# A change to a kernel

A Trainium2 kernel in Tile for eight cores. Each change is traced through the code before it is run; then its result is given, and at the end why.

## The inputs

From the reference program:

~~~python
kernel_name = 'mk_decoder_preln_d1_seqx_r4_ddf99a'
~~~

The reference program's inputs, by name, type and shape, before any split over the cores:

~~~text
x: bfloat16 [16, 256, 256]
ctx_1024: bfloat16 [16, 256, 256]
L0_attn_w_qkv: bfloat16 [256, 768]
L0_attn_w_out: bfloat16 [256, 256]
L0_xattn_igate_kernel: bfloat16 [768, 4]
L0_xattn_igate_bias: bfloat16 [4]
L0_xattn_fgate_kernel: bfloat16 [768, 4]
L0_xattn_fgate_bias: bfloat16 [4]
L0_xattn_outnorm_scale: bfloat16 [256]
L0_ffn_centroids: bfloat16 [16, 256]
L0_ffn_expert_biases: bfloat16 [16]
L0_ffn_Wr: bfloat16 [16, 256, 256]
L0_ffn_br: bfloat16 [16, 256]
L0_ffn_Ws: bfloat16 [2, 256, 256]
L0_ffn_bs: bfloat16 [2, 256]
~~~

## The kernel

This version passes the check below. Parts that the changes do not touch are left out, as marked.

~~~python
import ml_dtypes
import numpy as np
import concourse.bass as bass
import concourse.tile as tile
from concourse import mybir
F32 = mybir.dt.float32
BF16 = mybir.dt.bfloat16
ALU = mybir.AluOpType
ACT = mybir.ActivationFunctionType
# ... lines 10 to 15 stand in the diff
        "x": (core, None, None),
        "ctx_1024": (core, None, None),
        "L0_ffn_Wr": (core, None, None),
    }
def _tables():
    inv = (1.0 / np.float32(10000.0) ** (np.arange(0, 16, 2, dtype=np.float32) / np.float32(16))).astype(np.float32)
    freqs = np.outer(np.arange(256, dtype=np.float32), inv).astype(np.float32)
    ct = np.repeat(np.cos(freqs), 2, axis=1)
    st = np.repeat(np.sin(freqs), 2, axis=1)
# ... lines 25 to 46 stand in the diff
    wqkv, wout = ins["L0_attn_w_qkv"], ins["L0_attn_w_out"]
    wig, big_, wfg, bfg = (ins["L0_xattn_igate_kernel"], ins["L0_xattn_igate_bias"], ins["L0_xattn_fgate_kernel"], ins["L0_xattn_fgate_bias"])
    osc = ins["L0_xattn_outnorm_scale"]
    cen, eb = ins["L0_ffn_centroids"], ins["L0_ffn_expert_biases"]
# ... lines 51 to 59 stand in the diff
        def sc_tile(shape=(P, 2, 512)):
            return PS.tile(list(shape), F32, name="sc", tag="sc", bufs=2)
        def tr_tile(shape, dt=BF16):
            return PS.tile(shape, dt, name="tr", tag="g", bufs=4)
        def mm_tile(shape):
            return PS.tile(shape, F32, name="mm", tag="g", bufs=4)
        x_sb = C.tile([P, 4, 256], BF16, name="x_sb")
        xv = x.rearrange("b (t p) d -> p (b t) d", p=P)
        nc.sync.dma_start(out=x_sb[:, 0:2, :], in_=xv[:, 0:2, :])
        wq_sb = C.tile([P, 2, 768], BF16, name="wq_sb")
        nc.scalar.dma_start(out=wq_sb[:], in_=wqkv.rearrange("(c p) n -> p c n", p=P))
        ca = C.tile([P, 256], BF16, name="ca")
        nc.sync.dma_start(out=ca[:], in_=d_ca[:])
        S.preload_act_table_set("natural_log_exp_and_others")
        cst = C.tile([P, 256], F32, name="cst")
        nc.sync.dma_start(out=cst[:], in_=d_cs[:])
        nc.sync.dma_start(out=x_sb[:, 2:4, :], in_=xv[:, 2:4, :])
        wr_sb = C.tile([P, 2, 2, 256], BF16, name="wr_sb")
# ... lines 78 to 89 stand in the diff
        gbrow = C.tile([1, 8], BF16, name="gbrow")
        nc.sync.dma_start(out=gbrow[:, 0:4], in_=bfg.rearrange("(o h) -> o h", o=1))
        nc.sync.dma_start(out=gbrow[:, 4:8], in_=big_.rearrange("(o h) -> o h", o=1))
        osc_row = C.tile([1, 256], BF16, name="osc_row")
        nc.sync.dma_start(out=osc_row[:], in_=osc.rearrange("(o d) -> o d", o=1))
        ws_sb = C.tile([P, 2, 2, 256], BF16, name="ws_sb")
        nc.sync.dma_start(out=ws_sb[:], in_=Ws.rearrange("e (c p) d -> p e c d", p=P))
# ... lines 97 to 102 left out
        bss = C.tile([2, 256], BF16, name="bss")
        nc.sync.dma_start(out=bss[:], in_=bs[:, :])
# ... lines 105 to 112 stand in the diff
        V.memset(one_c[:], 1.0)
        ones_row = C.tile([1, 256], BF16, name="ones_row")
# ... lines 115 to 131 stand in the diff
            G.memset(g4[:].rearrange("p b c -> p (b c)").bitcast(F32), 0.0)
            g4s.append(g4)
        m2f = []
        for t in range(4):
            m = C.tile([P, 8], F32, name=f"m2f{t}")
            G.memset(m[:], 3.0e38)
            m2f.append(m)
        def rstd_of(src_tiles, n, tag):
            mv = W.tile([P, n, 2], F32, name=f"mv{tag}", tag=f"mv{tag}")
            for i, s in enumerate(src_tiles):
                st = W.tile([P, 6], F32, name="bnst", tag="bnst", bufs=4)
# ... lines 143 to 145 left out
            S.activation(out=ln[:], in_=mv[:, :, 1], func=ACT.Ln, bias=eps[:])
            rs = W.tile([P, n], F32, name=f"rs{tag}", tag=f"rs{tag}")
            S.activation(out=rs[:], in_=ln[:], func=ACT.Exp, scale=-0.5)
            return mv, rs
        wrt_my = C.tile([P, 2, 2, 256], BF16, name="wrt_my")
        wrt = C.tile([P, 8, 1024], BF16, name="wrt")
        def wprep():
            for e in range(2):
                pt = tr_tile([P, 2, 256])
# ... lines 155 to 161 stand in the diff
                    wrt[:], wrt_my[:].rearrange("p e c o -> p (e c o)"), remote_sem=recv, repeat="R p f -> S p R f"
                )
                cc.wait_inc(recv, inc, acquire=[wrt[:]])
        wpad = C.tile([P, 2, 32, 32], BF16, name="wpad")
        wqh = wq_sb[:, :, 0:512].rearrange("p c (h d) -> p c h d", d=16)
        def pad_weights(hs, copy):
            copy(out=wpad[:, :, hs, 0:16], in_=wqh[:, :, hs, :])
            for r in range(2):
                copy(out=wpad[:, :, hs, 16 + r : 32 : 2], in_=wqh[:, :, hs, 1 - r : 16 : 2])
        xnT = C.tile([P, 2, 512], BF16, name="xnT")
        kT = C.tile([P, 4, 512], BF16, name="kT")
        qT1 = C.tile([P, 4, 512], BF16, name="qT1")
        x1 = C.tile([P, 4, 256], F32, name="x1")
        x2 = C.tile([P, 4, 256], F32, name="x2")
        oscb = C.tile([P, 256], BF16, name="oscb")
        ctxT = C.tile([P, 2, 512], BF16, name="ctxT")
        wsT = C.tile([P, 2, 256], BF16, name="wsT")
        cenT = C.tile([P, 2, 16], BF16, name="cenT")
        wg8 = C.tile([P, 4, 8], BF16, name="wg8")
        def front_ln(b):
            Ts = (2 * b, 2 * b + 1)
            mv, rs = rstd_of([x_sb[:, t, :] for t in Ts], 2, "a")
            pt = tr_tile([P, 2, 256])
            for i, t in enumerate(Ts):
                xn = W.tile([P, 256], BF16, name="xn", tag="xn", bufs=2)
                V.tensor_scalar(out=xn[:], in0=x_sb[:, t, :], scalar1=mv[:, i, 0:1], scalar2=rs[:, i : i + 1], op0=ALU.subtract, op1=ALU.mult)
                for c in range(2):
                    T.transpose(pt[:, c, i * 128 : i * 128 + 128], xn[:, c * 128 : c * 128 + 128], ident)
            S.copy(out=xnT[:, :, b * 256 : b * 256 + 256], in_=pt[:])
        def front_qkv(b):
            Ts = (2 * b, 2 * b + 1)
# ... lines 193 to 221 stand in the diff
            V.memset(mneg[:].rearrange("p a b c -> p (a b c)").bitcast(F32), 0.0)
            for g in range(4):
                for jp in range(2):
                    ps = sc_tile()
                    for jj in range(2):
                        j = 2 * jp + jj
                        r = slice(32 * j, 32 * j + 32)
                        T.matmul(ps[:, jj, 0:128], lhsT=qT1[r, g, o : o + 128], rhs=kT[r, g, o : o + 128], start=True, stop=False, skip_group_check=True)
                        T.matmul(ps[:, jj, 128:384], lhsT=qT1[r, g, o + 128 : o + 256], rhs=kT[r, g, o : o + 256], start=False, stop=False, skip_group_check=True)
                    for jj in range(2):
                        dst = ps[:, jj, 0:512].rearrange("p (a m) -> p a m", a=2)[:, :, 0:128]
                        T.matmul(dst, lhsT=ident, rhs=mnat2, start=False, stop=True, skip_group_check=True)
                    h = 4 * g + 2 * jp
                    V.tensor_reduce(out=mneg[:, 0, 0, h : h + 2], in_=ps[:, :, 0:128], axis=AX.X, op=ALU.max, negate=True)
                    V.tensor_reduce(out=mneg[:, 1, 0, h : h + 2], in_=ps[:, :, 128:384], axis=AX.X, op=ALU.max, negate=True)
            V.tensor_copy(out=mneg[:, :, 1:4, 0:16], in_=mneg[:, :, 0:1, 0:16].to_broadcast([P, 2, 3, 16]))
            pt = tr_tile([P, 256])
            for i in range(2):
                T.transpose(pt[:, i * 128 : i * 128 + 128], mneg[:, i].rearrange("p a c -> p (a c)"), ident)
# ... lines 241 to 299 stand in the diff
            V.tensor_reduce(out=mx[:, 0:1], in_=rr, axis=AX.X, op=ALU.max)
            V.tensor_reduce(out=mx[:, 1:2], in_=rr, axis=AX.X, op=ALU.min)
            pm = tr_tile([1, 2, 128])
            for k in range(2):
                T.transpose(pm[:, k, :], mx[:, k : k + 1], ident)
            m2 = W.tile([1, 2], F32, name="m2", tag="m2")
            V.tensor_reduce(out=m2[:, 0:1], in_=pm[:, 0, :], axis=AX.X, op=ALU.max)
            V.tensor_reduce(out=m2[:, 1:2], in_=pm[:, 1, :], axis=AX.X, op=ALU.min)
            lo = W.tile([1, 1], F32, name="lo", tag="lo")
            V.tensor_scalar(out=lo[:], in0=m2[:, 1:2], scalar1=1e-25, scalar2=None, op0=ALU.is_lt)
# ... lines 310 to 343 stand in the diff
            V.tensor_copy(out=cenT[:], in_=pt[:])
        qTs = [C.tile([P, 2, 256], BF16, name=f"mq{b}") for b in range(2)]
        def mlstm_q(b):
            Ts = (2 * b, 2 * b + 1)
            mv, rs = rstd_of([x1[:, t, :] for t in Ts], 2, "b")
            pt = tr_tile([P, 2, 256])
            for i, t in enumerate(Ts):
                xn = W.tile([P, 256], BF16, name="xn", tag="xn", bufs=2)
                V.tensor_scalar(out=xn[:], in0=x1[:, t, :], scalar1=mv[:, i, 0:1], scalar2=rs[:, i : i + 1], op0=ALU.subtract, op1=ALU.mult)
# ... lines 353 to 442 stand in the diff
            V.tensor_tensor(out=ss[:], in0=ss[:], in1=r[:], op=ALU.mult)
            V.tensor_tensor(out=ss[:], in0=ss[:], in1=r[:], op=ALU.mult)
            S.activation(out=ss[:], in_=ss[:], func=ACT.Ln, scale=1.0 / 64, bias=eps[:])
# ... lines 446 to 455 stand in the diff
        osb = C.tile([P, 4, 256], BF16, name="osb")
        oall = C.tile([P, 4, 8, 256], BF16, name="oall")
        def moe(t):
            mv, rs = rstd_of([x2[:, t, :]], 1, "c")
            ub = W.tile([P, 256], BF16, name="ub", tag="ub")
            V.tensor_scalar(out=ub[:], in0=x2[:, t, :], scalar1=mv[:, 0, 0:1], scalar2=rs[:], op0=ALU.subtract, op1=ALU.mult)
            s1 = W.tile([P, 2], F32, name="s1", tag="s1")
            G.tensor_scalar(out=s1[:, 0:1], in0=rs[:], scalar1=1.0, scalar2=None, op0=ALU.add)
            G.tensor_tensor(out=s1[:, 1:2], in0=rs[:], in1=mv[:, 0, 0:1], op=ALU.mult)
            xu = W.tile([P, 256], F32, name="xu", tag="xu")
            G.tensor_scalar(out=xu[:], in0=x2[:, t, :], scalar1=s1[:, 0:1], scalar2=s1[:, 1:2], op0=ALU.mult, op1=ALU.subtract)
            pt = tr_tile([P, 2, 128])
# ... lines 468 to 476 left out
            sc = W.tile([P, 16], F32, name="scr", tag="scr")
# ... lines 478 to 495 left out
            po = mm_tile([P, 256])
# ... lines 497 to 500 left out
            for k in range(2):
# ... lines 502 to 516 left out
                for e8 in range(8):
                    e_ = 8 * k + e8
                    for c in range(2):
                        off = (e_ % 2) * 512 + c * 256
                        T.matmul(po[:], lhsT=gu[:, e8, c, :], rhs=wrt[:, e_ // 2, off : off + 256], start=False, stop=e_ == 15 and c == 1)
            V.tensor_tensor(out=osb[:, t, :], in0=po[:], in1=xu[:], op=ALU.add)
        def gather(t):
            with tc.collective(replica_groups=[list(range(8))], shared_outs=[oall[:, t]], sems=1) as cc:
                (recv,) = cc.sems
                inc = cc.remote_dma_broadcast_einops(oall[:, t], osb[:, t, :], remote_sem=recv, repeat="R p f -> S p R f")
                cc.wait_inc(recv, inc, acquire=[oall[:, t]])
            b, i = divmod(t, 2)
            ov = out.rearrange("(r b) (t p) d -> t b p r d", b=2, p=P)
            nc.sync.dma_start(out=ov[i, b], in_=oall[:, t])
# ... lines 531 to 557 stand in the diff
~~~

## The check

Each version is built for the chip and then run in the instruction-level simulator with its race detector on. The run must end, and the outputs must be finite and agree with the reference within bounds. A version can fail by a data race, a semaphore race, a deadlock, NaN or inf, wrong values, a read of memory that it has not written, or a refusal by the build. The simulator fills memory that was never written with NaN and refuses most reads of bytes that still belong to an earlier tile. Tile gives a tile its slot at its first write; tiles of one tag take their slots in the order in which the code first writes them, while other ready work may be reordered; a deadlock over slots is found when the kernel is built.

## Change 1, to the kernel above

~~~diff
--- before.py
+++ after.py
@@ -10,6 +10,7 @@
 AX = mybir.AxisListType
 P = 128
 BIG = 1.0e30
+NWARM = 10
 def input_shard_spec():
     core = ("core_a", "core_b", "hbm")
     return {
@@ -25,22 +26,20 @@
     st[:, 0::2] *= -1.0
     cs = np.tile(np.concatenate([ct.T, st.T], axis=0), (4, 1))
     i = np.arange(128)
-    nid = np.zeros((128, 4), np.float32)
-    nid[:4] = -np.eye(4)
     ntri = np.where(i[:, None] <= i[None, :], -1.0, 0.0)
-    ff = np.concatenate([ntri, -np.ones((128, 128)), nid], axis=1).astype(np.float32)
+    nid = -np.eye(8, dtype=np.float32)
     ident = np.eye(128, dtype=np.float32)
     perm = ((i[:, None] // 32 == i[None, :] // 32) & (i[:, None] % 16 == i[None, :] % 16)).astype(np.float32)
     mnat = np.where(i[None, :] <= i[:, None], 0.0, -BIG)
     mtr = np.where(i[None, :] >= i[:, None], 0.0, -BIG)
-    hcol = np.zeros((128, 4), np.float32)
-    for h in range(4):
+    hcol = np.zeros((128, 8), np.float32)
+    for h in range(8):
         for j in range(2):
             hcol[32 * j + h, h] = 1.0
     cenb = ident - (i[:, None] // 64 == i[None, :] // 64) / 64.0
     ca = np.concatenate([ident, perm], axis=1).astype(ml_dtypes.bfloat16)
-    cb = np.concatenate([mnat, mnat, mtr, mtr, cenb, hcol], axis=1).astype(ml_dtypes.bfloat16)
-    return cs.astype(np.float32), ff, ca, cb
+    cb = np.concatenate([mnat, mnat, mtr, mtr, cenb, ntri, -np.ones((128, 128)), hcol], axis=1).astype(ml_dtypes.bfloat16)
+    return cs.astype(np.float32), nid, ca, cb
 def kernel(tc, ins, outs):
     nc = tc.nc
     x, ctx = ins["x"], ins["ctx_1024"]
@@ -51,9 +50,9 @@
     Wr, br, Ws, bs = ins["L0_ffn_Wr"], ins["L0_ffn_br"], ins["L0_ffn_Ws"], ins["L0_ffn_bs"]
     out = outs[0]
     V, S, G, T = nc.vector, nc.scalar, nc.gpsimd, nc.tensor
-    cs_np, ff_np, ca_np, cb_np = _tables()
+    cs_np, nid_np, ca_np, cb_np = _tables()
     d_cs = nc.inline_tensor(cs_np, name="c_cs")
-    d_ff = nc.inline_tensor(ff_np, name="c_ff")
+    d_nid = nc.inline_tensor(nid_np, name="c_nid")
     d_ca = nc.inline_tensor(ca_np, name="c_ca")
     d_cb = nc.inline_tensor(cb_np, name="c_cb")
     with tc.sbuf_pool(name="cst", bufs=1) as C, tc.sbuf_pool(name="wk", bufs=2) as W, tc.psum_pool(name="ps", bufs=2) as PS:
@@ -78,12 +77,12 @@
         nc.sync.dma_start(out=wr_sb[:], in_=Wr.rearrange("e (c p) d -> p e c d", p=P))
         ctx_sb = C.tile([P, 4, 256], BF16, name="ctx_sb")
         nc.sync.dma_start(out=ctx_sb[:], in_=ctx.rearrange("b (t p) d -> p (b t) d", p=P))
-        cb = C.tile([P, 644], BF16, name="cb")
+        cb = C.tile([P, 904], BF16, name="cb")
         nc.sync.dma_start(out=cb[:], in_=d_cb[:])
         wo_sb = C.tile([P, 2, 256], BF16, name="wo_sb")
         nc.sync.dma_start(out=wo_sb[:], in_=wout.rearrange("(c p) n -> p c n", p=P))
-        ff = C.tile([P, 260], F32, name="ff")
-        nc.sync.dma_start(out=ff[:], in_=d_ff[:])
+        nid8 = C.tile([8, 8], F32, name="nid8")
+        nc.sync.dma_start(out=nid8[:], in_=d_nid[:])
         wg_sb = C.tile([P, 6, 2, 4], BF16, name="wg_sb")
         nc.sync.dma_start(out=wg_sb[:, :, 0, :], in_=wfg.rearrange("(c p) n -> p c n", p=P))
         nc.sync.dma_start(out=wg_sb[:, :, 1, :], in_=wig.rearrange("(c p) n -> p c n", p=P))
@@ -105,8 +104,8 @@
         ident, perm = ca[:, 0:128], ca[:, 128:256]
         mnat2 = cb[:, 0:256].rearrange("p (a m) -> p a m", a=2)
         mtr2 = cb[:, 256:512].rearrange("p (a m) -> p a m", a=2)
-        cenb, hcol = cb[:, 512:640], cb[:, 640:644]
-        ntri, nones, nid4 = ff[:, 0:128], ff[:, 128:256], ff[0:4, 256:260]
+        cenb, hcol = cb[:, 512:640], cb[:, 896:904]
+        ntri2, ntri, nones = cb[:, 640:896], cb[:, 640:768], cb[:, 768:896]
         eps = C.tile([P, 1], F32, name="eps")
         V.memset(eps[:], 1e-5)
         one_c = C.tile([P, 1], F32, name="one_c")
@@ -115,17 +114,28 @@
         G.memset(ones_row[:], 1.0)
         half_row = C.tile([2, 128], BF16, name="half_row")
         G.memset(half_row[:], 0.5)
-        onesf = C.tile([4, 256], F32, name="onesf")
+        onesf = C.tile([8, 256], F32, name="onesf")
         G.memset(onesf[:], 1.0)
         vaug = C.tile([P, 4, 16, 17], BF16, name="vaug")
         G.memset(vaug[:, :, :, 16:17], 1.0)
-        vc = C.tile([P, 4, 4, 65], BF16, name="vc")
-        G.memset(vc[:, :, :, 64:65], 1.0)
-        mrow = []
-        for b in range(2):
-            mr = C.tile([P, 256], BF16, name=f"mrow{b}")
-            G.memset(mr[:].bitcast(F32), 0.0)
-            mrow.append(mr)
+        vc = C.tile([P, 4, 4, 64], BF16, name="vc")
+        ones_col = C.tile([P, 1], BF16, name="ones_col")
+        V.memset(ones_col[:], 1.0)
+        mr = C.tile([P, 256], BF16, name="mr")
+        G.memset(mr[:].bitcast(F32), 0.0)
+        lfh = C.tile([P, 2, 20], BF16, name="lfh")
+        G.memset(lfh[:].rearrange("p a b -> p (a b)").bitcast(F32), 0.0)
+        lfl = C.tile([P, 2, 20], BF16, name="lfl")
+        G.memset(lfl[:].rearrange("p a b -> p (a b)").bitcast(F32), 0.0)
+        wgi = C.tile([P, 4, 2, 8], BF16, name="wgi")
+        G.memset(wgi[:].rearrange("p a b c -> p (a b c)").bitcast(F32), 0.0)
+        gbi = C.tile([1, 2, 8], BF16, name="gbi")
+        G.memset(gbi[:].rearrange("p a b -> p (a b)").bitcast(F32), 0.0)
+        junk = C.tile([P, 512], BF16, name="junk")
+        V.memset(junk[:].bitcast(F32), 0.0)
+        pw = mm_tile([P, 512])
+        for k in range(NWARM):
+            T.matmul(pw[:], lhsT=junk[:, 0:128], rhs=junk[:], start=True, stop=True)
         g4s, ngs = [], []
         for t in range(4):
             g4 = C.tile([P, 4, 32], BF16, name=f"g4{t}")
@@ -155,7 +165,7 @@
                 for dc in range(2):
                     for oc in range(2):
                         T.transpose(pt[:, dc, oc * 128 : oc * 128 + 128], wr_sb[:, e, oc, dc * 128 : dc * 128 + 128], ident)
-                S.copy(out=wrt_my[:, e, :, :], in_=pt[:])
+                V.tensor_copy(out=wrt_my[:, e, :, :], in_=pt[:])
             with tc.collective(replica_groups=[list(range(8))], shared_outs=[wrt[:]], sems=1) as cc:
                 (recv,) = cc.sems
                 inc = cc.remote_dma_broadcast_einops(
@@ -193,29 +203,32 @@
             o = b * 256
             qcs = W.tile([P, 4, 256], BF16, name="qcs", tag="qcs")
             csb = cst[:].unsqueeze(1).to_broadcast([P, 2, 256])
-            for hb, dst in ((16, kT[:, :, o : o + 256]), (0, qcs[:])):
-                pp = sc_tile((P, 4, 256))
-                for g2 in range(2):
-                    for g in (2 * g2, 2 * g2 + 1):
+            for g2 in range(2):
+                gs = slice(2 * g2, 2 * g2 + 2)
+                for hb, dst in ((0, qcs[:, gs, :]), (16, kT[:, gs, o : o + 256])):
+                    pp = mm_tile([P, 2, 256])
+                    for k in range(2):
+                        h0 = hb + 8 * g2 + 4 * k
                         for c in range(2):
                             T.matmul(
-                                pp[:, g, :],
-                                lhsT=wpad[:, c, hb + 4 * g : hb + 4 * g + 4, :].rearrange("p h d -> p (h d)"),
+                                pp[:, k, :],
+                                lhsT=wpad[:, c, h0 : h0 + 4, :].rearrange("p h d -> p (h d)"),
                                 rhs=xnT[:, c, o : o + 256],
                                 start=c == 0,
                                 stop=c == 1,
                             )
-                    V.tensor_tensor(out=dst[:, 2 * g2 : 2 * g2 + 2, :], in0=pp[:, 2 * g2 : 2 * g2 + 2, :], in1=csb, op=ALU.mult)
+                    V.tensor_tensor(out=dst, in0=pp[:], in1=csb, op=ALU.mult)
             for g2 in range(2):
                 pr = mm_tile([P, 2, 256])
                 for k in range(2):
                     T.matmul(pr[:, k, :], lhsT=perm, rhs=qcs[:, 2 * g2 + k, :], start=True, stop=True)
                 S.copy(out=qT1[:, 2 * g2 : 2 * g2 + 2, o : o + 256], in_=pr[:])
-            pv = mm_tile([P, 2, 256])
-            for i, t in enumerate(Ts):
-                for c in range(2):
-                    T.matmul(pv[:, i, :], lhsT=xnT[:, c, t * 128 : t * 128 + 128], rhs=wq_sb[:, c, 512:768], start=c == 0, stop=c == 1)
-            S.copy(out=vaug[:, Ts[0] : Ts[0] + 2, :, 0:16], in_=pv[:].rearrange("p i (h d) -> p i h d", d=16))
+                if g2 == 0:
+                    pv = mm_tile([P, 2, 256])
+                    for i, t in enumerate(Ts):
+                        for c in range(2):
+                            T.matmul(pv[:, i, :], lhsT=xnT[:, c, t * 128 : t * 128 + 128], rhs=wq_sb[:, c, 512:768], start=c == 0, stop=c == 1)
+                    S.copy(out=vaug[:, Ts[0] : Ts[0] + 2, :, 0:16], in_=pv[:].rearrange("p i (h d) -> p i h d", d=16))
         def true_max(b):
             o = b * 256
             mneg = W.tile([P, 2, 4, 32], BF16, name="mneg", tag="mneg", bufs=1)
@@ -241,59 +254,75 @@
             mT = W.tile([P, 256], BF16, name="mT", tag="mT", bufs=1)
             V.tensor_copy(out=mT[:], in_=pt[:])
             return mT
-        def attn_group(b, g, oacc, mT):
+        def scores(b, s_, mT=None):
+            o = b * 256
+            g, jp = divmod(s_, 2)
+            ps = sc_tile()
+            for jj in range(2):
+                j = 2 * jp + jj
+                h = 4 * g + j
+                r = slice(32 * j, 32 * j + 32)
+                last = mT is None
+                kw = {} if last else {"skip_group_check": True}
+                T.matmul(ps[:, jj, 0:256], lhsT=kT[r, g, o : o + 128], rhs=qT1[r, g, o : o + 256], start=True, stop=last, **kw)
+                T.matmul(ps[:, jj, 256:384], lhsT=kT[r, g, o + 128 : o + 256], rhs=qT1[r, g, o + 128 : o + 256], start=last, stop=last, **kw)
+                if not last:
+                    one_h = ident[r, 32 * j + h : 32 * j + h + 1].to_broadcast([32, 128])
+                    T.matmul(ps[:, jj, 0:256], lhsT=one_h, rhs=mT[r, :], start=False, stop=False, skip_group_check=True)
+                    T.matmul(ps[:, jj, 256:384], lhsT=one_h, rhs=mT[r, 128:256], start=False, stop=True, skip_group_check=True)
+            return ps
+        def probs(ps):
+            pT = W.tile([P, 2, 512], BF16, name="pT", tag="pT", bufs=4)
+            S.activation(out=pT[:, :, 0:384], in_=ps[:, :, 0:384], func=ACT.Exp, scale=0.25)
+            dg = pT[:].rearrange("p j (a m) -> p j a m", a=2)[:, :, :, 0:128]
+            G.affine_select(out=dg, in_=dg, pattern=[[0, 2], [0, 2], [1, 128]], compare_op=ALU.is_ge, fill=0.0, base=0, channel_multiplier=-1)
+            return pT
+        ria = [C.tile([P, 2, 16], F32, name=f"ria{b}") for b in range(2)]
+        oaccs, ons = {}, {}
+        def pv_step(b, s_, pT):
             t0, t1_ = 2 * b, 2 * b + 1
-            o = b * 256
-            pss = []
-            for jp in range(2):
-                ps = sc_tile()
-                for jj in range(2):
-                    j = 2 * jp + jj
-                    h = 4 * g + j
-                    r = slice(32 * j, 32 * j + 32)
-                    last = mT is None
-                    kw = {} if last else {"skip_group_check": True}
-                    T.matmul(ps[:, jj, 0:256], lhsT=kT[r, g, o : o + 128], rhs=qT1[r, g, o : o + 256], start=True, stop=last, **kw)
-                    T.matmul(ps[:, jj, 256:384], lhsT=kT[r, g, o + 128 : o + 256], rhs=qT1[r, g, o + 128 : o + 256], start=last, stop=last, **kw)
-                    if not last:
-                        one_h = ident[r, 32 * j + h : 32 * j + h + 1].to_broadcast([32, 128])
-                        T.matmul(ps[:, jj, 0:256], lhsT=one_h, rhs=mT[r, :], start=False, stop=False, skip_group_check=True)
-                        T.matmul(ps[:, jj, 256:384], lhsT=one_h, rhs=mT[r, 128:256], start=False, stop=True, skip_group_check=True)
-                pss.append(ps)
-            for jp in range(2):
-                ps = pss[jp]
-                pT = W.tile([P, 2, 512], BF16, name="pT", tag="pT", bufs=4)
-                S.activation(out=pT[:, :, 0:384], in_=ps[:, :, 0:384], func=ACT.Exp, scale=0.25)
-                dg = pT[:].rearrange("p j (a m) -> p j a m", a=2)[:, :, :, 0:128]
-                G.affine_select(out=dg, in_=dg, pattern=[[0, 2], [0, 2], [1, 128]], compare_op=ALU.is_ge, fill=0.0, base=0, channel_multiplier=-1)
-                for jj in range(2):
-                    h = 4 * g + 2 * jp + jj
-                    hh = h % 8
-                    T.matmul(oacc[:, 0, hh, :], lhsT=pT[:, jj, 0:128], rhs=vaug[:, t0, h, :], start=True, stop=True)
-                    T.matmul(oacc[:, 1, hh, :], lhsT=pT[:, jj, 128:256], rhs=vaug[:, t0, h, :], start=True, stop=False)
-                    T.matmul(oacc[:, 1, hh, :], lhsT=pT[:, jj, 256:384], rhs=vaug[:, t1_, h, :], start=False, stop=True)
-        ria = [C.tile([P, 2, 16], F32, name=f"ria{b}") for b in range(2)]
-        def attn(b, mT=None):
-            Ts = (2 * b, 2 * b + 1)
-            on = W.tile([P, 2, 16, 16], BF16, name="on", tag="on")
-            for half in range(2):
-                oacc = mm_tile([P, 2, 8, 17])
-                for gg in range(2):
-                    attn_group(b, 2 * half + gg, oacc, mT)
+            if s_ % 4 == 0:
+                oaccs[b] = mm_tile([P, 2, 8, 17])
+            if s_ == 0:
+                ons[b] = W.tile([P, 2, 16, 16], BF16, name="on", tag="on")
+            oacc = oaccs[b]
+            for jj in range(2):
+                h = 2 * s_ + jj
+                hh = h % 8
+                T.matmul(oacc[:, 0, hh, :], lhsT=pT[:, jj, 0:128], rhs=vaug[:, t0, h, :], start=True, stop=True)
+                T.matmul(oacc[:, 1, hh, :], lhsT=pT[:, jj, 128:256], rhs=vaug[:, t0, h, :], start=True, stop=False)
+                T.matmul(oacc[:, 1, hh, :], lhsT=pT[:, jj, 256:384], rhs=vaug[:, t1_, h, :], start=False, stop=True)
+            if s_ % 4 == 3:
+                half = s_ // 4
                 hs = slice(8 * half, 8 * half + 8)
                 ri = ria[b][:, :, hs]
                 V.reciprocal(out=ri, in_=oacc[:, :, :, 16])
-                V.tensor_tensor(out=on[:, :, hs, :], in0=oacc[:, :, :, 0:16], in1=ri.unsqueeze(3).to_broadcast([P, 2, 8, 16]), op=ALU.mult)
-            for i, t in enumerate(Ts):
-                pt = tr_tile([P, 2, 128])
-                for c in range(2):
-                    T.transpose(pt[:, c, :], on[:, i, 8 * c : 8 * c + 8, :].rearrange("p h d -> p (h d)"), ident)
-                oT = W.tile([P, 2, 128], BF16, name="oT", tag="oT")
-                S.copy(out=oT[:], in_=pt[:])
-                pa = mm_tile([P, 256])
-                for c in range(2):
-                    T.matmul(pa[:], lhsT=oT[:, c, :], rhs=wo_sb[:, c, :], start=c == 0, stop=c == 1)
-                V.tensor_tensor(out=x1[:, t, :], in0=pa[:], in1=x_sb[:, t, :], op=ALU.add)
+                V.tensor_tensor(out=ons[b][:, :, hs, :], in0=oacc[:, :, :, 0:16], in1=ri.unsqueeze(3).to_broadcast([P, 2, 8, 16]), op=ALU.mult)
+        oTs = {}
+        def out_tr(b, i):
+            t = 2 * b + i
+            pt = tr_tile([P, 2, 128])
+            for c in range(2):
+                T.transpose(pt[:, c, :], ons[b][:, i, 8 * c : 8 * c + 8, :].rearrange("p h d -> p (h d)"), ident)
+            oTs[t] = W.tile([P, 2, 128], BF16, name="oT", tag="oT", bufs=4)
+            if b == 0:
+                V.tensor_copy(out=oTs[t][:], in_=pt[:])
+            else:
+                S.copy(out=oTs[t][:], in_=pt[:])
+        def out_proj(b, i):
+            t = 2 * b + i
+            pa = mm_tile([P, 256])
+            for c in range(2):
+                T.matmul(pa[:], lhsT=oTs[t][:, c, :], rhs=wo_sb[:, c, :], start=c == 0, stop=c == 1)
+            V.tensor_tensor(out=x1[:, t, :], in0=pa[:], in1=x_sb[:, t, :], op=ALU.add)
+        def redo(b):
+            mT = true_max(b)
+            for s_ in range(8):
+                pv_step(b, s_, probs(scores(b, s_, mT)))
+            for i in range(2):
+                out_tr(b, i)
+                out_proj(b, i)
+            mlstm_q(b)
         def unsafe_flag(b):
             mx = W.tile([P, 2], BF16, name="mx", tag="mx")
             rr = ria[b][:].rearrange("p a h -> p (a h)")
@@ -310,34 +339,37 @@
             fl = W.tile([1, 1], mybir.dt.int32, name="fl", tag="fl")
             V.scalar_tensor_tensor(out=fl[:], in0=m2[:, 0:1], scalar=1e15, in1=lo[:], op0=ALU.is_gt, op1=ALU.max)
             return fl
-        def prep_a():
-            for b in range(2):
-                pt = tr_tile([P, 2, 256])
-                for i in range(2):
-                    for c in range(2):
-                        T.transpose(pt[:, c, i * 128 : i * 128 + 128], ctx_sb[:, 2 * b + i, c * 128 : c * 128 + 128], ident)
-                S.copy(out=ctxT[:, :, b * 256 : b * 256 + 256], in_=pt[:])
+        def prep_ctxT(b):
+            pt = tr_tile([P, 2, 256])
+            for i in range(2):
+                for c in range(2):
+                    T.transpose(pt[:, c, i * 128 : i * 128 + 128], ctx_sb[:, 2 * b + i, c * 128 : c * 128 + 128], ident)
+            V.tensor_copy(out=ctxT[:, :, b * 256 : b * 256 + 256], in_=pt[:])
+        def prep_vc(b):
+            pv = mm_tile([P, 2, 256])
+            for i in range(2):
+                for c in range(2):
+                    tk = slice((2 * b + i) * 128, (2 * b + i) * 128 + 128)
+                    T.matmul(pv[:, i, c * 128 : c * 128 + 128], lhsT=ctxT[:, c, tk], rhs=cenb, start=True, stop=True)
+            V.tensor_copy(out=vc[:, 2 * b : 2 * b + 2, :, :], in_=pv[:].rearrange("p i (h d) -> p i h d", d=64))
+        def prep_gw():
             wgv = wg_sb[:].rearrange("p c g h -> p c (g h)")
             G.tensor_scalar(out=wg8[:, 0:2], in0=wgv[:, 0:2], scalar1=8.0, scalar2=None, op0=ALU.mult)
             G.tensor_tensor(out=wg8[:, 2:4], in0=wgv[:, 2:4], in1=wgv[:, 4:6], op=ALU.add)
             for b in range(2):
-                pv = mm_tile([P, 2, 256])
-                for i in range(2):
-                    for c in range(2):
-                        tk = slice((2 * b + i) * 128, (2 * b + i) * 128 + 128)
-                        T.matmul(pv[:, i, c * 128 : c * 128 + 128], lhsT=ctxT[:, c, tk], rhs=cenb, start=True, stop=True)
-                S.copy(out=vc[:, 2 * b : 2 * b + 2, :, 0:64], in_=pv[:].rearrange("p i (h d) -> p i h d", d=64))
+                G.tensor_copy(out=wgi[:, :, b, 4 * b : 4 * b + 4], in_=wg8[:, :, 4:8])
+                G.tensor_copy(out=gbi[:, b, 4 * b : 4 * b + 4], in_=gbrow[:, 4:8])
+            G.tensor_tensor(out=wsm[:], in0=ws_sb[:, 0], in1=ws_sb[:, 1], op=ALU.add)
+        wsm = C.tile([P, 2, 256], BF16, name="wsm")
         def prep_b():
             po = mm_tile([P, 256])
             T.matmul(po[:], lhsT=ones_row[:, 0:128], rhs=osc_row[:], start=True, stop=True)
-            S.copy(out=oscb[:], in_=po[:])
-            wsm = W.tile([P, 2, 256], BF16, name="wsm", tag="wsm", bufs=1)
-            G.tensor_tensor(out=wsm[:], in0=ws_sb[:, 0], in1=ws_sb[:, 1], op=ALU.add)
+            V.tensor_copy(out=oscb[:], in_=po[:])
             pt = tr_tile([P, 2, 256])
             for dc in range(2):
                 for oc in range(2):
                     T.transpose(pt[:, dc, oc * 128 : oc * 128 + 128], wsm[:, oc, dc * 128 : dc * 128 + 128], ident)
-            S.mul(out=wsT[:], in_=pt[:], mul=0.5)
+            V.tensor_scalar(out=wsT[:], in0=pt[:], scalar1=0.5, scalar2=None, op0=ALU.mult)
             pt = tr_tile([P, 2, 16])
             for c in range(2):
                 T.transpose(pt[:, c, :], cen_sb[:, c * 128 : c * 128 + 128], ident[0:16, 0:16])
@@ -353,90 +385,120 @@
                 for c in range(2):
                     T.transpose(pt[:, c, i * 128 : i * 128 + 128], xn[:, c * 128 : c * 128 + 128], ident)
             S.mul(out=qTs[b][:], in_=pt[:], mul=0.125)
+        gt = {}
+        def gates_ctx():
+            gt["pf"] = mm_tile([P, 4, 8])
+            gt["prow"] = mm_tile([8, 256])
+            pf, prow = gt["pf"], gt["prow"]
+            for t in range(4):
+                T.matmul(pf[:, t, :], lhsT=ones_row[:, 0:128], rhs=gbrow[:], start=t == 0, stop=False, skip_group_check=True)
+                for c in range(2):
+                    T.matmul(pf[:, t, :], lhsT=ctxT[:, c, t * 128 : t * 128 + 128], rhs=wg8[:, 2 + c, :], start=False, stop=False, skip_group_check=True)
+            for b in range(2):
+                T.matmul(prow[:], lhsT=gbi[:, b, :], rhs=ones_row[:], start=b == 0, stop=False, skip_group_check=True)
+                for c in range(2):
+                    T.matmul(prow[:], lhsT=wgi[:, 2 + c, b, :], rhs=ctxT[:, c, b * 256 : b * 256 + 256], start=False, stop=False, skip_group_check=True)
+        def gates():
+            pf, prow = gt["pf"], gt["prow"]
+            for t in range(4):
+                b, i = divmod(t, 2)
+                for c in range(2):
+                    T.matmul(pf[:, t, :], lhsT=qTs[b][:, c, i * 128 : i * 128 + 128], rhs=wg8[:, c, :], start=False, stop=c == 1, skip_group_check=True)
+            for b in range(2):
+                for c in range(2):
+                    T.matmul(prow[:], lhsT=wgi[:, c, b, :], rhs=qTs[b][:, c, :], start=False, stop=False, skip_group_check=True)
+            lf = W.tile([P, 4, 4], F32, name="lf", tag="lf", bufs=1)
+            ex = W.tile([P, 4, 4], F32, name="ex", tag="ex", bufs=1)
+            fp = pf[:, :, 0:4]
+            S.activation(out=ex[:], in_=fp, func=ACT.Abs)
+            S.activation(out=ex[:], in_=ex[:], func=ACT.Exp, scale=-1.0)
+            S.activation(out=ex[:], in_=ex[:], func=ACT.Ln, bias=one_c[:])
+            V.scalar_tensor_tensor(out=lf[:], in0=fp, scalar=0.0, in1=ex[:], op0=ALU.min, op1=ALU.subtract)
+            def padded(tl):
+                return tl[:, :, 0:16].rearrange("p b (i h) -> p b i h", i=2)[:, :, :, 0:4]
+            lfv = lf[:].rearrange("p (b i) h -> p b i h", b=2)
+            V.tensor_copy(out=padded(lfh), in_=lfv)
+            V.tensor_tensor(out=padded(lfl), in0=lfv, in1=padded(lfh), op=ALU.subtract)
+            for tl in (lfh, lfl):
+                fl = tl[:].rearrange("p a b -> p (a b)")
+                for b in range(2):
+                    T.matmul(prow[:], lhsT=fl[:, 16 * b : 16 * b + 8], rhs=ntri2, start=False, stop=False, skip_group_check=True)
+                    T.matmul(prow[:, 128:256], lhsT=fl[:, 16 * b + 8 : 16 * b + 16], rhs=ntri, start=False, stop=tl is lfl and b == 1, skip_group_check=True)
+            M = W.tile([8, 256], F32, name="M", tag="M", bufs=1)
+            V.tensor_tensor_scan(out=M[:], data0=onesf[:], data1=prow[:], initial=-3.0e38, op0=ALU.mult, op1=ALU.max)
+            pcs = mm_tile([P, 2, 2, 8])
+            def cs_mm(dst, i, first, last):
+                todo = [(ntri, 0)] if i == 0 else [(nones, 0), (ntri, 1)]
+                todo = [(w, padded(tl)[:, :, ii, :]) for tl in (lfh, lfl) for w, ii in todo]
+                for k, (w, rhs) in enumerate(todo):
+                    T.matmul(dst, lhsT=w, rhs=rhs, start=first and k == 0, stop=last and k == len(todo) - 1, skip_group_check=True)
+            for i in range(2):
+                cs_mm(pcs[:, 0, i, :], i, True, True)
+            for i in range(2):
+                cs_mm(pcs[:, 1, i, :], i, True, False)
+                T.matmul(pcs[:, 1, i, :], lhsT=M[:, i * 128 : i * 128 + 128], rhs=nid8[:], start=False, stop=True, skip_group_check=True)
+            V.tensor_scalar(out=mr[0:8], in0=M[:], scalar1=-1.0, scalar2=None, op0=ALU.mult)
+            V.scalar_tensor_tensor(out=mr[32:40], in0=M[:], scalar=-1.0, in1=mr[0:8], op0=ALU.mult, op1=ALU.subtract)
+            ai = W.tile([P, 4, 4], F32, name="ai", tag="ai", bufs=1)
+            V.tensor_copy(out=ai[:], in_=pf[:, :, 4:8])
+            at = W.tile([P, 2, 8], F32, name="at", tag="at", bufs=1)
+            V.tensor_tensor(
+                out=at[:].rearrange("p i (b h) -> p i b h", b=2),
+                in0=ai[:].rearrange("p (b i) h -> p i b h", b=2),
+                in1=pcs[:, 0].rearrange("p i (b h) -> p i b h", b=2),
+                op=ALU.add,
+            )
+            et = W.tile([P, 2, 8], F32, name="et", tag="et", bufs=1)
+            S.activation(out=et[:], in_=pcs[:, 1], func=ACT.Exp)
+            gt["at"], gt["et"] = at, et
         def mlstm(b):
             Ts = (2 * b, 2 * b + 1)
             o = b * 256
             qT = qTs[b]
-            mr = mrow[b]
-            pf = mm_tile([P, 2, 8])
-            prow = mm_tile([4, 256])
-            for i, t in enumerate(Ts):
-                for c in range(2):
-                    T.matmul(pf[:, i, :], lhsT=ctxT[:, c, t * 128 : t * 128 + 128], rhs=wg8[:, 2 + c, :], start=c == 0, stop=False)
-                for c in range(2):
-                    T.matmul(pf[:, i, :], lhsT=qT[:, c, i * 128 : i * 128 + 128], rhs=wg8[:, c, :], start=False, stop=False)
-                T.matmul(pf[:, i, :], lhsT=ones_row[:, 0:128], rhs=gbrow[:], start=False, stop=True)
-            for c in range(2):
-                T.matmul(prow[:], lhsT=wg8[:, 2 + c, 4:8], rhs=ctxT[:, c, o : o + 256], start=c == 0, stop=False, skip_group_check=True)
-            for c in range(2):
-                T.matmul(prow[:], lhsT=wg8[:, c, 4:8], rhs=qT[:, c, :], start=False, stop=False, skip_group_check=True)
-            T.matmul(prow[:], lhsT=gbrow[:, 4:8], rhs=ones_row[:], start=False, stop=False, skip_group_check=True)
-            lf = W.tile([P, 2, 4], F32, name="lf", tag="lf")
-            ex = W.tile([P, 2, 4], F32, name="ex", tag="ex")
-            fp = pf[:, :, 0:4]
-            V.tensor_scalar(out=lf[:], in0=fp, scalar1=-1.0, scalar2=None, op0=ALU.mult)
-            V.tensor_tensor(out=ex[:], in0=lf[:], in1=fp, op=ALU.min)
-            S.activation(out=ex[:], in_=ex[:], func=ACT.Exp)
-            S.activation(out=ex[:], in_=ex[:], func=ACT.Ln, bias=one_c[:])
-            V.scalar_tensor_tensor(out=lf[:], in0=fp, scalar=0.0, in1=ex[:], op0=ALU.min, op1=ALU.subtract)
-            T.matmul(prow[:], lhsT=lf[:, 0, :], rhs=ff[:, 0:256], start=False, stop=False, skip_group_check=True)
-            T.matmul(prow[:, 128:256], lhsT=lf[:, 1, :], rhs=ntri, start=False, stop=True, skip_group_check=True)
-            pcs = mm_tile([P, 2, 2, 4])
-            T.matmul(pcs[:, 0, 0, :], lhsT=ntri, rhs=lf[:, 0, :], start=True, stop=True)
-            T.matmul(pcs[:, 0, 1, :], lhsT=nones, rhs=lf[:, 0, :], start=True, stop=False)
-            T.matmul(pcs[:, 0, 1, :], lhsT=ntri, rhs=lf[:, 1, :], start=False, stop=True)
-            M = W.tile([4, 256], F32, name="M", tag="M")
-            V.tensor_tensor_scan(out=M[:], data0=onesf[:], data1=prow[:], initial=-3.0e38, op0=ALU.mult, op1=ALU.max)
-            V.tensor_scalar(out=mr[0:4], in0=M[:], scalar1=-1.0, scalar2=None, op0=ALU.mult)
-            V.scalar_tensor_tensor(out=mr[32:36], in0=M[:], scalar=-1.0, in1=mr[0:4], op0=ALU.mult, op1=ALU.subtract)
-            ai = W.tile([P, 2, 4], F32, name="ai", tag="ai")
-            V.tensor_copy(out=ai[:], in_=pf[:, :, 4:8])
-            at = W.tile([P, 2, 4], F32, name="at", tag="at")
-            V.tensor_tensor(out=at[:], in0=ai[:], in1=pcs[:, 0], op=ALU.add)
-            T.matmul(pcs[:, 1, 0, :], lhsT=ntri, rhs=lf[:, 0, :], start=True, stop=False)
-            T.matmul(pcs[:, 1, 0, :], lhsT=M[:, 0:128], rhs=nid4, start=False, stop=True)
-            T.matmul(pcs[:, 1, 1, :], lhsT=nones, rhs=lf[:, 0, :], start=True, stop=False)
-            T.matmul(pcs[:, 1, 1, :], lhsT=ntri, rhs=lf[:, 1, :], start=False, stop=False)
-            T.matmul(pcs[:, 1, 1, :], lhsT=M[:, 128:256], rhs=nid4, start=False, stop=True)
-            et = W.tile([P, 2, 4], F32, name="et", tag="et")
-            S.activation(out=et[:], in_=pcs[:, 1], func=ACT.Exp)
+            at, et = gt["at"], gt["et"]
+            cv = mm_tile([P, 2, 4, 64])
+            if b == 0:
+                gt["dn"] = mm_tile([P, 2, 2, 4])
+            dn = gt["dn"][:, b]
+            def decay(h):
+                hb = 4 * b + h
+                pp = sc_tile()
+                T.matmul(pp[:, 0, 0:256], lhsT=hcol[:, hb : hb + 1].to_broadcast([P, 128]), rhs=mr[:], start=True, stop=False, skip_group_check=True)
+                T.matmul(pp[:, 0, 256:384], lhsT=hcol[:, hb : hb + 1].to_broadcast([P, 128]), rhs=mr[:, 128:256], start=False, stop=False, skip_group_check=True)
+                dst = pp[:, 0, 0:512].rearrange("p (a m) -> p a m", a=2)[:, :, 0:128]
+                T.matmul(dst, lhsT=ident, rhs=mtr2, start=False, stop=True, skip_group_check=True)
+                r = slice(64 * (h % 2), 64 * (h % 2) + 64)
+                hp = h // 2
+                T.matmul(pp[:, 1, 0:256], lhsT=ctxT[r, hp, o : o + 128], rhs=qT[r, hp, :], start=True, stop=True)
+                T.matmul(pp[:, 1, 256:384], lhsT=ctxT[r, hp, o + 128 : o + 256], rhs=qT[r, hp, 128:256], start=True, stop=True)
+                D = W.tile([P, 384], BF16, name="D", tag="D", bufs=3)
+                S.activation(out=D[:, 0:256], in_=pp[:, 0, 0:256], func=ACT.Exp, bias=at[:, 0, hb : hb + 1])
+                S.activation(out=D[:, 256:384], in_=pp[:, 0, 256:384], func=ACT.Exp, bias=at[:, 1, hb : hb + 1])
+                cm = W.tile([P, 384], BF16, name="cm", tag="cm", bufs=3)
+                V.tensor_tensor(out=cm[:], in0=pp[:, 1, 0:384], in1=D[:], op=ALU.mult)
+                return cm
+            def values(h, cm):
+                T.matmul(cv[:, 0, h, :], lhsT=cm[:, 0:128], rhs=vc[:, Ts[0], h, :], start=True, stop=True)
+                T.matmul(dn[:, 0, h : h + 1], lhsT=cm[:, 0:128], rhs=ones_col[:], start=True, stop=True)
+                T.matmul(cv[:, 1, h, :], lhsT=cm[:, 128:256], rhs=vc[:, Ts[0], h, :], start=True, stop=False)
+                T.matmul(cv[:, 1, h, :], lhsT=cm[:, 256:384], rhs=vc[:, Ts[1], h, :], start=False, stop=True)
+                T.matmul(dn[:, 1, h : h + 1], lhsT=cm[:, 128:256], rhs=ones_col[:], start=True, stop=False)
+                T.matmul(dn[:, 1, h : h + 1], lhsT=cm[:, 256:384], rhs=ones_col[:], start=False, stop=True)
+            yield
+            cms = []
+            for h in range(4):
+                cms.append(decay(h))
+                if h > 0:
+                    values(h - 1, cms[h - 1])
+                yield
+            values(3, cms[3])
+            sq = W.tile([P, 2, 4, 64], F32, name="sq", tag="sq")
+            S.activation(out=sq[:], in_=cv[:], func=ACT.Square)
+            ss = W.tile([P, 2, 4], F32, name="ss", tag="ss")
+            V.tensor_reduce(out=ss[:], in_=sq[:], axis=AX.X, op=ALU.add)
             den = W.tile([P, 2, 4], F32, name="den", tag="den")
-            ss = W.tile([P, 2, 4], F32, name="ss", tag="ss")
-            sq = W.tile([P, 2, 4, 64], F32, name="sq", tag="sq")
-            cvs = []
-            for hp in range(2):
-                h2 = slice(2 * hp, 2 * hp + 2)
-                pk = sc_tile()
-                for hh in range(2):
-                    r = slice(64 * hh, 64 * hh + 64)
-                    T.matmul(pk[:, hh, 0:256], lhsT=ctxT[r, hp, o : o + 128], rhs=qT[r, hp, :], start=True, stop=True)
-                    T.matmul(pk[:, hh, 256:384], lhsT=ctxT[r, hp, o + 128 : o + 256], rhs=qT[r, hp, 128:256], start=True, stop=True)
-                pd = sc_tile()
-                for hh in range(2):
-                    h = 2 * hp + hh
-                    T.matmul(pd[:, hh, 0:256], lhsT=hcol[:, h : h + 1].to_broadcast([P, 128]), rhs=mr[:], start=True, stop=False, skip_group_check=True)
-                    T.matmul(pd[:, hh, 256:384], lhsT=hcol[:, h : h + 1].to_broadcast([P, 128]), rhs=mr[:, 128:256], start=False, stop=False, skip_group_check=True)
-                    dst = pd[:, hh, 0:512].rearrange("p (a m) -> p a m", a=2)[:, :, 0:128]
-                    T.matmul(dst, lhsT=ident, rhs=mtr2, start=False, stop=True, skip_group_check=True)
-                D = W.tile([P, 2, 384], BF16, name="D", tag="D")
-                for hh in range(2):
-                    h = 2 * hp + hh
-                    S.activation(out=D[:, hh, 0:256], in_=pd[:, hh, 0:256], func=ACT.Exp, bias=at[:, 0, h : h + 1])
-                    S.activation(out=D[:, hh, 256:384], in_=pd[:, hh, 256:384], func=ACT.Exp, bias=at[:, 1, h : h + 1])
-                cm = W.tile([P, 2, 384], BF16, name="cm", tag="cm")
-                V.tensor_tensor(out=cm[:], in0=pk[:, :, 0:384], in1=D[:], op=ALU.mult)
-                cv = mm_tile([P, 2, 2, 65])
-                cvs.append(cv)
-                for hh in range(2):
-                    h = 2 * hp + hh
-                    T.matmul(cv[:, 0, hh, :], lhsT=cm[:, hh, 0:128], rhs=vc[:, Ts[0], h, :], start=True, stop=True)
-                    T.matmul(cv[:, 1, hh, :], lhsT=cm[:, hh, 128:256], rhs=vc[:, Ts[0], h, :], start=True, stop=False)
-                    T.matmul(cv[:, 1, hh, :], lhsT=cm[:, hh, 256:384], rhs=vc[:, Ts[1], h, :], start=False, stop=True)
-                S.activation(out=sq[:, :, h2, :], in_=cv[:, :, :, 0:64], func=ACT.Square)
-                dv = den[:, :, h2]
-                V.scalar_tensor_tensor(out=dv, in0=cv[:, :, :, 64], scalar=-1.0, in1=et[:, :, h2], op0=ALU.mult, op1=ALU.max)
-                V.tensor_tensor(out=dv, in0=dv, in1=cv[:, :, :, 64], op=ALU.max)
-                V.tensor_reduce(out=ss[:, :, h2], in_=sq[:, :, h2, :], axis=AX.X, op=ALU.add)
+            V.scalar_tensor_tensor(out=den[:], in0=dn, scalar=-1.0, in1=et[:, :, 4 * b : 4 * b + 4], op0=ALU.mult, op1=ALU.max)
+            V.tensor_tensor(out=den[:], in0=den[:], in1=dn, op=ALU.max)
             V.tensor_scalar(out=den[:], in0=den[:], scalar1=1e-6, scalar2=None, op0=ALU.add)
             r = W.tile([P, 2, 4], F32, name="r", tag="r")
             V.reciprocal(out=r[:], in_=den[:])
@@ -446,10 +508,8 @@
             S.activation(out=ss[:], in_=ss[:], func=ACT.Exp, scale=-0.5)
             V.tensor_tensor(out=r[:], in0=r[:], in1=ss[:], op=ALU.mult)
             nm = W.tile([P, 2, 4, 64], BF16, name="nm", tag="nm")
-            for hp in range(2):
-                h2 = slice(2 * hp, 2 * hp + 2)
-                V.tensor_tensor(out=nm[:, :, h2, :], in0=cvs[hp][:, :, :, 0:64], in1=r[:, :, h2].unsqueeze(3).to_broadcast([P, 2, 2, 64]), op=ALU.mult)
             for i, t in enumerate(Ts):
+                V.tensor_tensor(out=nm[:, i], in0=cv[:, i], in1=r[:, i].unsqueeze(2).to_broadcast([P, 4, 64]), op=ALU.mult)
                 nv = nm[:, i].rearrange("p h d -> p (h d)")
                 V.tensor_tensor(out=nv, in0=nv, in1=oscb[:], op=ALU.mult)
                 V.tensor_tensor(out=x2[:, t, :], in0=nv, in1=x1[:, t, :], op=ALU.add)
@@ -531,27 +591,54 @@
         def redo_if_unsafe(b, fl):
             flag = nc.values_load(fl[0:1, 0:1], skip_runtime_bounds_check_because="the flag is a comparison result, 0 or 1")
             with tc.If(flag != 0, preferred_fallthrough_block=False):
-                attn(b, true_max(b))
-                mlstm_q(b)
+                redo(b)
+        PEO = tc.manual_schedule(engines={mybir.EngineType.PE})
         front_ln(0)
+        pad_weights(slice(0, 16), V.tensor_copy)
         pad_weights(slice(16, 32), V.tensor_copy)
-        pad_weights(slice(0, 16), V.tensor_copy)
+        front_ln(1)
         front_qkv(0)
-        front_ln(1)
         front_qkv(1)
-        wprep()
-        prep_a()
-        attn(0)
-        fl0 = unsafe_flag(0)
-        mlstm_q(0)
-        attn(1)
-        prep_b()
-        redo_if_unsafe(0, fl0)
-        mlstm(0)
-        fl1 = unsafe_flag(1)
-        mlstm_q(1)
-        redo_if_unsafe(1, fl1)
-        mlstm(1)
+        prep_gw()
+        fls = {}
+        with PEO:
+            extra = {
+                1: [lambda: prep_ctxT(0)],
+                2: [lambda: prep_ctxT(1)],
+                3: [lambda: prep_vc(0)],
+                4: [lambda: prep_vc(1)],
+                5: [wprep],
+                7: [prep_b],
+                11: [lambda: out_tr(0, 0), lambda: out_tr(0, 1)],
+                12: [lambda: out_proj(0, 0), lambda: out_proj(0, 1)],
+                13: [lambda: fls.update({0: unsafe_flag(0)})],
+                15: [lambda: mlstm_q(0)],
+            }
+            steps = [(b, s_) for b in range(2) for s_ in range(8)]
+            pend = [scores(*steps[0]), scores(*steps[1])]
+            pTs = []
+            for k, st in enumerate(steps):
+                pTs.append(probs(pend[k]))
+                if k + 2 < 16:
+                    pend.append(scores(*steps[k + 2]))
+                if k > 0:
+                    pv_step(*steps[k - 1], pTs[k - 1])
+                for f in extra.get(k, ()):
+                    f()
+            pv_step(*steps[15], pTs[15])
+            out_tr(1, 0)
+            out_tr(1, 1)
+            out_proj(1, 0)
+            out_proj(1, 1)
+            fls[1] = unsafe_flag(1)
+            redo_if_unsafe(0, fls[0])
+            gates_ctx()
+            mlstm_q(1)
+            redo_if_unsafe(1, fls[1])
+            gates()
+            for b in range(2):
+                for _ in mlstm(b):
+                    pass
         for t in range(4):
             moe(t)
             gather(t)
~~~

### Trace

1. Inventory in diff order.
 - Constants: `NWARM`; `nid` becomes -eye(8); `hcol` becomes 128×8; `ntri` and nones move from the F32 `ff` into the BF16 `cb` (904 columns).
 - Set-up: `nid8`, `onesf` [8,256], `vc` 64 wide, `ones_col`, one `mr`, zeroed `lfh`/`lfl`/`wgi`/`gbi`, `junk`, and warm-up matmuls into `pw` (tag g).
 - `wprep` evacuates on V. `front_qkv` uses tag g instead of sc.
 - Attention is split into `scores`, `probs`, `pv_step`, `out_tr`, `out_proj` and `redo`.
 - `prep_a` is split three ways, `wsm` moves to C, and `prep_b` evacuates on V.
 - Gates for both batches share `pf`, `prow`, `pcs`; `mlstm` is a generator with `cv` and a shared `dn`.
 - The driver holds PE to code order through `tc.manual_schedule`.

2. Column map of `cb`: mnat twice 0:256, mtr twice 256:512, cenb 512:640, ntri 640:768, nones 768:896, hcol 896:904. The sum is 904, matching the tile, and `ntri2 = cb[:, 640:896]` is [ntri | nones] as `ff[:, 0:256]` was. Entries 0 and ±1 are exact in BF16.

3. Memsets through `bitcast(F32)`: `mr` 256 BF16 gives 128 words, `lfh` 40 gives 20, `wgi` 64 gives 32, `gbi` 16 gives 8, `junk` 512 gives 256. All are whole. `junk` is zeroed before the warm-up; `pw` is [P,512] F32, one bank, never read, so only its matmuls hold the slot.

4. `front_qkv`: `mm_tile([P, 2, 256])` is 2 KiB, one bank. `h0 = hb + 8 * g2 + 4 * k` equals the old `hb + 4 * g`: for hb=16, g2=1, k=1 it is 28:32. Group k=0 closes before k=1's start clears the bank's bits; the data stays. Both `pad_weights` halves run first, and `front_ln(1)` precedes `front_qkv(1)`.

5. PSUM capacity: sc is 2 slots of 2 banks, g is 4 of one bank, 8 in all. Can PE in code order block on g? In the attention loop only `oaccs[b]` spans iterations. The first is written at k=1 (s_=0) and finished at k=4 (s_=3); the second runs k=5 to k=8, the third k=9 to 12, the fourth k=13 to the step after the loop. Between, k=5 writes two `wprep` tiles and k=7 three `prep_b` tiles. Each is read by V with no later PE work in its way, so it frees. One long-lived tile leaves three slots, taken from a pool of free slots, so PE always moves on.

6. sc: `pend` starts with two tiles. At k=0, `scores(steps[2])` needs slot 0, freed by the Exp in `probs(pend[0])`, which needs no later PE instruction. At k=13 the last scores, step 15, are written. `pT` has 4 buffers; `pTs[k-1]` is consumed one iteration later.

7. Order of extras: `prep_ctxT` at k=1,2 precedes `prep_vc` at 3,4. `ons[0]` is complete at k=8 (step 7), `out_tr(0, ·)` is at 11, `out_proj` at 12, `unsafe_flag(0)` at 13 reads `ria[0]` written at k=4 and 8, and `mlstm_q(0)` at 15 reads `x1`. `wsm` is bound in the kernel body before `prep_gw()` is called, and written there before `prep_b`. `fl` has two buffers: both flags fit.

8. `redo`: it is called after all attention, so the third `on` tile takes a slot whose `out_tr` reads came earlier. For `redo_if_unsafe(1, ...)`, `pf` and `prow` are open, leaving two g slots. Its largest need is `oacc` alone during the eight steps, then `pt` and `pa` in turn. Two slots suffice. `qTs[1]` is rewritten before `gates` reads it; batch 0's redo is earlier still.

9. Accumulation in `pf`: the start at t=0 clears the bank's bits; t=1..3 begin with `start=False` on clear bits and overwrite. The Trainium skill's PSUM page states that behaviour, and it allows several column groups with one start. Nothing else writes this bank before `gates` adds the q part, since two live tiles never share a bank. `prow` starts with a [8,256] product covering all its columns, so later terms add.

10. Does the 8-row packing align? `padded` gives positions 0-3 and 8-11 for b=0, and 20-23 and 28-31 for b=1 in the flat 40. `fl[:, 16:24]` is four zeros then 20-23, so b=1 lands in rows 4-7; `fl[:, 24:32]` likewise gives 28-31. For b=0, 0:8 and 8:16 put values in rows 0-3. The zeroed gaps were memset. `wgi` and `gbi` place the i gate at 4b:4b+4, matching. High plus low BF16 parts keep about 16 bits of `lf`.

11. `cs_mm` gives `rhs` [P,2,4] to a [P,8] output: 8 elements each, in b,h order, with partitions in dim 0. Whether the builder insists on equal rank is not settled by a printed line. In `pcs`, the starts come one after another: `pcs[:,1,0]` receives its M term before `pcs[:,1,1]` starts, and finished data survives bit clearing. The M product is F32 on both sides, `nid8` [8,8].

12. Abs then Exp gives exp(-|f|), as the old min(-f, f) did. The ScalarE page lists abs as filler in every table set. `lfl` is lf minus its BF16 rounding, both SBUF inputs at partition 0.

13. `mr[0:8]` and `mr[32:40]` match `hcol` rows 32j+h for h<8; other rows are zero. The second write has inputs both starting in quadrant 0, so the cross-quadrant hang condition is not met.

14. `mlstm`: `cv` is 512 F32, exactly one bank; `dn` has 16 columns. In `values`, `cv[:,1,h]` starts and finishes before any other start in that bank; the same holds for `dn[:,1,h]`. b=1's starts clear only bits over b=0's finished `dn`. Slots: pf, prow, pcs free after `ai`, the scan and `et`, none needing later PE output; then cv, dn, cv fit in four.

15. `decay`: bank 0 has start, then columns 256:384 on clear bits, then the mask; bank 1 has two closed groups. A third `pp` waits on the D activations and the `cm` product of head 0, neither needing `values`. One PSUM input per V instruction in `cm`, `den` and `nm`. `ss` reduces [P,2,4,64] to [P,2,4]; `r[:, i].unsqueeze(2)` broadcasts to [P,4,64]. `vc` is fully written by both `prep_vc` calls and `ones_col` is memset.

16. Weighing: no fault followed to a failure. Riskiest is the `fl[:, 16 * b : ...]` offset trick over the 20-wide pad, closed by positions 20-23 landing in rows 4-7 with zeroed gaps; next is g-slot pressure under fixed PE order, closed by at most two long-lived tiles at once before the gates. Residual doubts are the [P,2,4] operand and conditionals inside the manual schedule. The forecast is a pass.

Verdict before the run: it passes the check (chance of passing: 77 in 100).

### Result

The version deadlocked.

~~~text
concourse.bass_interp.DeadlockException: Deadlock detected!
Tile tr_1127 (needed by I-1051, BassTileConditionalBlock from kernel.py::593) is waiting for a slot of tag 'g' of pool 'ps' (bufs=4); only 2 of that tag's slots are held (by mm_1003, mm_1004), but this control-flow block can't start until as many are free as its body uses.
If the tiles on a line above must be live at the same time, raise bufs= for their tag or give some of them another tag.
Core 0, ins I-1322, InstMatmult from kernel.py::406 deadlocked waiting for instruction I-1051, BassTileConditionalBlock from kernel.py::593 to start in instruction I-1322
Core 0, ins I-1323, InstMatmult from kernel.py::406 deadlocked waiting for instruction I-1322, InstMatmult from kernel.py::406 to start in instruction I-1323
Core 0, ins I-1324, InstMatmult from kernel.py::406 deadlocked waiting for instruction I-1323, InstMatmult from kernel.py::406 to start in instruction I-1324
Core 0, ins I-1326, InstMatmult from kernel.py::406 deadlocked waiting for instruction I-1321, InstActivation from kernel.py::387 to complete in instruction I-1326
Core 0, ins I-1327, InstMatmult from kernel.py::406 deadlocked waiting for instruction I-1321, InstActivation from kernel.py::387 to complete in instruction I-1327
Core 0, ins I-1327, InstMatmult from kernel.py::406 deadlocked waiting for instruction I-1323, InstMatm
~~~

## Trying a fix

`kernel.py::593` is the `tc.If` of `redo_if_unsafe`. I-1322 and I-1323 at line 406 are q products of `gates`, and I-1321 at line 387 is the `S.mul` of `mlstm_q`. So I-1051 is batch 1's conditional. The change calls `gates_ctx()` before it. `mm_1003` and `mm_1004` are `pf` and `prow`, held until `gates` reads them. `redo` writes eight g tiles in turn: one in `true_max`, two `oacc`, two `pt`, two `pa`, and one in `mlstm_q`. The block must find all the slots its body uses free before it starts; two of four are too few. Step 8 counted only tiles live together. Each side then waits for the other. Both accumulators must open after the join. Raising `bufs` is impossible, since sc and g fill all eight banks. Batch 0's conditional already precedes `gates_ctx()`.

~~~diff
--- before.py
+++ after.py
@@ -633,7 +633,7 @@
             fls[1] = unsafe_flag(1)
             redo_if_unsafe(0, fls[0])
-            gates_ctx()
             mlstm_q(1)
             redo_if_unsafe(1, fls[1])
+            gates_ctx()
             gates()
             for b in range(2):
~~~

At both conditionals every earlier g tile has its last reader before the block, so all four slots can become free. Afterwards `pf`, `prow` and `pcs` occupy three, and `cv` and `dn` follow as those are read. The inputs of `gates_ctx` are not changed by `redo`, and its sums keep their order. No memory is added. The remaining risk is a second fault in the new gates or `mlstm` that the deadlock hid. Chance of passing: 86 in 100.

The patched version passed the check.

The pass confirms the cause and the order: with `gates_ctx()` after `redo_if_unsafe(1, fls[1])`, the deadlock is cured, though the patched version was not run on a chip. It gives up opening the context products before the conditional. "Both accumulators must open after the join" is too strong: by the message's rule, the body's one-bank tiles could perhaps come from tag `sc` instead, whose two slots hold nothing needed later.

## Why change 1 failed

The deciding rule comes from the message: a control-flow block cannot start until as many slots of a tag are free as its body uses for tiles it first writes. Tiles live together inside the body do not measure that need; its exact size is not printed, only that two free slots were too few. The original kernel was safe because it wrote `pf` and `prow` inside `mlstm(b)`, after that batch's redo, so neither was held across the `tc.If`.

On a chip. The build stops while the instructions are being ordered, so no program exists and nothing reaches a chip.

The trace in hindsight. Step 8 went wrong. It saw the exact place, "`pf` and `prow` are open, leaving two g slots", then closed with "Two slots suffice". It counted the body's tiles live at one moment, as if slots could be handed out one by one while the block runs, and assumed without checking that a `tc.If` body gets slots like straight-line code.

The printed order of the four calls was enough to raise the doubt, since two tiles stay open across a block whose body uses the same tag. Step 16 repeated the error with "at most two long-lived tiles at once before the gates", and left "conditionals inside the manual schedule" as a residual doubt without following it. The slot counts in steps 5, 6 and 14 concern code outside the block and survive a recount.

To carry over. When a change moves a tile's first write ahead of a Tile conditional and leaves its last use after it, compare the slots of that tag still free with all (at most `bufs=`) that the conditional's body uses for tiles it first writes, since the block must find them free before it starts.
